# V-projection start-up: the schedule of the last weight piece for the first six token blocks, and the draining of their PSUM accumulators

A Trainium2 kernel in raw Bass for eight cores, reviewed for correctness before it was run.

## The reference

~~~python
import numpy as np
import jax
import jax.numpy as jnp
def _softmax(x, axis=-1):
    return jax.nn.softmax(x, axis=axis)
def _gelu(x):
    return jax.nn.gelu(x, approximate=True)
def _silu(x):
    return jax.nn.silu(x)
def _sigmoid(x):
    return jax.nn.sigmoid(x)
def _layernorm(x, axis=-1, eps=1e-5):
    m = jnp.mean(x, axis=axis, keepdims=True)
    v = jnp.var(x, axis=axis, keepdims=True)
    return (x - m) / jnp.sqrt(v + eps)
def _scatter_add(tgt, idx, src, axis=0):
    return tgt.at[idx].add(src)
def _segment_sum(src, seg, n):
    return jax.ops.segment_sum(src, seg, n)
kernel_name = 'mk_recurrent_d1_jaxref_4096_6a0637'
def setup_inputs(seed: int = 0):
    np.random.seed(seed)
    _w = jnp.asarray
    def _L0_attn_setup():
        import math
        import jax, jax.numpy as jnp
        import numpy as np
        B, T, E = (2, 2048, 4096)
        H, HKV = (32, 8)
        DH = E // H
        G = H // HKV
        ROPE_THETA = 500000.0
        ROPE_FACTOR = 32.0
        HI_FREQ_FACTOR = 4.0
        LO_FREQ_FACTOR = 1.0
        ORIG_CTX = 8192
        def _rope_cos_sin(t_len):
            inv_freq = 1.0 / ROPE_THETA ** (jnp.arange(0, DH, 2, dtype=jnp.float32) / DH)
            wavelen = 2.0 * math.pi / inv_freq
            cut_lo = ORIG_CTX / HI_FREQ_FACTOR
            cut_hi = ORIG_CTX / LO_FREQ_FACTOR
            inv_freq = jnp.where(wavelen > cut_hi, inv_freq / ROPE_FACTOR, inv_freq)
            smooth = (ORIG_CTX / wavelen - LO_FREQ_FACTOR) / (HI_FREQ_FACTOR - LO_FREQ_FACTOR)
            smoothed = (1.0 - smooth) * inv_freq / ROPE_FACTOR + smooth * inv_freq
            is_medium = ~(wavelen < cut_hi) & ~(wavelen > cut_lo)
            inv_freq = jnp.where(is_medium, smoothed, inv_freq)
            pos = jnp.arange(t_len, dtype=jnp.float32)
            freqs = pos[:, None] * inv_freq[None, :]
            emb = jnp.concatenate([freqs, freqs], axis=-1)
            return (jnp.cos(emb), jnp.sin(emb))
        def _rotate_half(x):
            x1, x2 = jnp.split(x, 2, axis=-1)
            return jnp.concatenate([-x2, x1], axis=-1)
        key = jax.random.key(seed)
        kx, kq, kk, kv, ko = jax.random.split(key, 5)
        w = lambda k, shape: jax.random.normal(k, shape, jnp.float32) * 0.02
        return {'x': jax.random.normal(kx, (B, T, E), jnp.float32), 'Wq': w(kq, (E, E)), 'Wk': w(kk, (HKV * DH, E)), 'Wv': w(kv, (HKV * DH, E)), 'Wo': w(ko, (E, E))}
    _L0_attn_in = _L0_attn_setup()
    def _L0_ffn_setup():
        import jax, jax.numpy as jnp
        import numpy as np
        ALPHA = 32
        R = 16
        SCALING = ALPHA / R
        key = jax.random.key(seed)
        k1, k2, k3, k4 = jax.random.split(key, 4)
        B_, S, D = (4, 2048, 4096)
        H, r, O = (8, R, 4096)
        x = jax.random.normal(k1, (B_, S, D), dtype=jnp.float32)
        A = jax.random.normal(k2, (H, r, D), dtype=jnp.float32) * 0.02
        Bm = jax.random.normal(k3, (H, O, r), dtype=jnp.float32) * 0.02
        Wr = jax.random.normal(k4, (H, D), dtype=jnp.float32) * 0.02
        br = jnp.zeros((H,), dtype=jnp.float32)
        return {'x': x, 'A': A, 'B': Bm, 'Wr': Wr, 'br': br}
    _L0_ffn_in = _L0_ffn_setup()
    _d = {
        "L0_attn_x": _L0_attn_in["x"],
        "L0_attn_Wq": _L0_attn_in["Wq"],
        "L0_attn_Wk": _L0_attn_in["Wk"],
        "L0_attn_Wv": _L0_attn_in["Wv"],
        "L0_attn_Wo": _L0_attn_in["Wo"],
        "L0_ffn_A": _L0_ffn_in["A"],
        "L0_ffn_B": _L0_ffn_in["B"],
        "L0_ffn_Wr": _L0_ffn_in["Wr"],
        "L0_ffn_br": _L0_ffn_in["br"],
    }
    _x0 = _d["L0_attn_x"]
    _d["L0_attn_x"] = jax.random.normal(jax.random.fold_in(jax.random.key(seed), 1), (8, 2048, 4096), dtype=_x0.dtype)
    del _x0
    return _d
def reference(L0_attn_x, L0_attn_Wq, L0_attn_Wk, L0_attn_Wv, L0_attn_Wo, L0_ffn_A, L0_ffn_B, L0_ffn_Wr, L0_ffn_br):
    def _L0_attn_ref(x, Wq, Wk, Wv, Wo):
        import math
        import jax, jax.numpy as jnp
        import numpy as np
        B, T, E = (2, 2048, 4096)
        H, HKV = (32, 8)
        DH = E // H
        G = H // HKV
        ROPE_THETA = 500000.0
        ROPE_FACTOR = 32.0
        HI_FREQ_FACTOR = 4.0
        LO_FREQ_FACTOR = 1.0
        ORIG_CTX = 8192
        def _rope_cos_sin(t_len):
            inv_freq = 1.0 / ROPE_THETA ** (jnp.arange(0, DH, 2, dtype=jnp.float32) / DH)
            wavelen = 2.0 * math.pi / inv_freq
            cut_lo = ORIG_CTX / HI_FREQ_FACTOR
            cut_hi = ORIG_CTX / LO_FREQ_FACTOR
            inv_freq = jnp.where(wavelen > cut_hi, inv_freq / ROPE_FACTOR, inv_freq)
            smooth = (ORIG_CTX / wavelen - LO_FREQ_FACTOR) / (HI_FREQ_FACTOR - LO_FREQ_FACTOR)
            smoothed = (1.0 - smooth) * inv_freq / ROPE_FACTOR + smooth * inv_freq
            is_medium = ~(wavelen < cut_hi) & ~(wavelen > cut_lo)
            inv_freq = jnp.where(is_medium, smoothed, inv_freq)
            pos = jnp.arange(t_len, dtype=jnp.float32)
            freqs = pos[:, None] * inv_freq[None, :]
            emb = jnp.concatenate([freqs, freqs], axis=-1)
            return (jnp.cos(emb), jnp.sin(emb))
        def _rotate_half(x):
            x1, x2 = jnp.split(x, 2, axis=-1)
            return jnp.concatenate([-x2, x1], axis=-1)
        b, t, _ = x.shape
        q = (x @ Wq.T).reshape(b, t, H, DH).transpose(0, 2, 1, 3)
        k = (x @ Wk.T).reshape(b, t, HKV, DH).transpose(0, 2, 1, 3)
        v = (x @ Wv.T).reshape(b, t, HKV, DH).transpose(0, 2, 1, 3)
        cos, sin = _rope_cos_sin(t)
        cos = cos.astype(x.dtype)[None, None]
        sin = sin.astype(x.dtype)[None, None]
        q = q * cos + _rotate_half(q) * sin
        k = k * cos + _rotate_half(k) * sin
        qg = q.reshape(b, HKV, G, t, DH)
        scores = jnp.einsum('bhgtd,bhkd->bhgtk', qg.astype(jnp.float32), k.astype(jnp.float32)) / math.sqrt(DH)
        causal = jnp.tril(jnp.ones((t, t), dtype=bool))
        scores = jnp.where(causal[None, None, None], scores, jnp.finfo(jnp.float32).min)
        attn = jax.nn.softmax(scores, axis=-1).astype(x.dtype)
        ctx = jnp.einsum('bhgtk,bhkd->bhgtd', attn, v)
        out = ctx.reshape(b, H, t, DH).transpose(0, 2, 1, 3).reshape(b, t, E)
        return out @ Wo.T
    def _L0_ffn_ref(x, A, B, Wr, br):
        import jax, jax.numpy as jnp
        import numpy as np
        ALPHA = 32
        R = 16
        SCALING = ALPHA / R
        H = A.shape[0]
        router_logits = jnp.einsum('bsd,hd->bsh', x, Wr) + br
        scores = H * jax.nn.softmax(router_logits, axis=-1)
        low = jnp.einsum('bsd,hrd->bshr', x, A)
        out = jnp.einsum('bshr,hor,bsh->bso', low, B, scores)
        return SCALING * out
    x = L0_attn_x
    xn = _layernorm(x, axis=-1)
    s = _L0_attn_ref(xn, L0_attn_Wq, L0_attn_Wk, L0_attn_Wv, L0_attn_Wo)
    g = _silu(_L0_ffn_ref(xn, L0_ffn_A, L0_ffn_B, L0_ffn_Wr, L0_ffn_br))
    x = x + s * g
    return x
~~~

## The kernel before

This version failed with a data race:

~~~text
RaceCondition: Single-core race (core 0)
READ(big_43) without proper synchronization with prior op WRITE(big_43) which is Activation instruction #44, but this READ is only synchronized with Activation instructions through #43.
Prior Instruction I-25493 : ACT TensorCopy out=[dt.bfloat16@big_43_set+28800:[[65536, 128], [512, 8], [1, 128]]] in=[dt.bfloat16@C1_set:[[1024, 128], [1, 1024]]]  update:S[tr_ev]++1
Current Instruction I-2185 :  PE Matmult out=[dt.float32@S1_set+512:[[1024, 128], [1, 512]]] in=[dt.bfloat16@wv_61_set+14336:[[16384, 128], [1, 512]], dt.bfloat16@big_43_set+30848:[[65536, 128], [1, 128]]] start_tensor_calc=False stop_tensor_calc=False tile_size=(128, 128) tile_position=(0, 0) 
~~~

Parts that the change does not touch are left out, as marked.

~~~python
import math
import numpy as np
from contextlib import ExitStack
import concourse.bass as bass
import concourse.mybir as mybir
from concourse.bass_utils import run_bass_kernel_spmd
F32 = mybir.dt.float32
BF16 = mybir.dt.bfloat16
AF = mybir.ActivationFunctionType
ALU = mybir.AluOpType
AX = mybir.AxisListType
CSHIFT = 12.0
ISQ = 1.0 / math.sqrt(128.0)
LN_EPS = 1e-5
T, E, HKV, GQ = 2048, 4096, 8, 4
NEC = E // 128
TBL = T // 128
TCH = T // 512
NJ = T // 128
NS = HKV * GQ
LAG = 2
NXS = 8
AWN = 136
NVB = 6
UNITS = [("v", 0, tb) for tb in range(TBL)]
UNITS += [("k", 0, tc) for tc in range(TCH)] + [("q", 0, tc) for tc in range(TCH)]
UNITS += [("v", 1, tb) for tb in range(TBL)]
U_V0, U_K0, U_Q0, U_V1 = 0, TBL, TBL + TCH, TBL + 2 * TCH
U_Q1 = 2 * TBL + 2 * TCH
N_DENSE = 1
UNITS += [("q", 1, tc) for tc in range(TCH)]
HEAD_UNITS = {0: list(range(U_Q1 + N_DENSE, U_Q1 + TCH))}
# ... lines 33 to 40 left out
NU = len(UNITS)
# ... lines 42 to 48 left out
SLICES = [("k", 0), ("q", 0), ("a", 0), ("q", 1)]
# ... lines 50 to 54 left out
SIDX = {s: i for i, s in enumerate(SLICES)}
UEND = {}
# ... lines 57 to 61 left out
PIECES = sl_pieces(("k", 0)) + sl_pieces(("q", 0))
# ... lines 63 to 65 left out
N_A = len(PIECES)
HEAD_CASTS = {}
# ... lines 68 to 85 left out
N_H = len(PIECES)
PIECES += [("b", 0, 2), ("b", 0, 3)]
N_B = len(PIECES)
for _eb in range(2, NEC):
    PIECES += sl_pieces(("o", _eb))
PIDX = {p: i for i, p in enumerate(PIECES)}
# ... lines 92 to 104 left out
TILES = []
# ... lines 106 to 113 left out
NT = len(TILES)
PR, MK, LASTP, D_AT = [], [], {}, {}
# ... lines 116 to 125 left out
LAST_OF = {n: ck for ck, n in LASTP.items()}
H_FIRST = {}
# ... lines 128 to 134 left out
PLACE = [place(n) for n in range(NT)]
EXPR = {"A": (128, 1024), "B": (256, 640), "F": (0, 1024)}
# ... lines 137 to 142 left out
FILL, U_SLOT = [], {}
# ... lines 144 to 152 left out
U_AT = {}
for _u, _n in U_SLOT.items():
    U_AT[_n] = _u
OUNITS = [(eb, tc) for eb in range(NEC) for tc in range(TCH)]
NO = len(OUNITS)
O_END = {eb: TCH * (eb + 1) for eb in range(NEC)}
NOF = 2
OFILL = [[] for _ in range(NT + LAG)]
# ... lines 161 to 164 left out
def build_nc():
# ... lines 166 to 184 left out
    with ExitStack() as ctx:
        BASE = (nc.sbuf_base + 31) // 32 * 32
        ST = BASE + 131072
        R = ST + 8192
        CN = R + 71680
        def at(name, off, cols, dt):
            return nc.alloc_sbuf_tensor_at(name, [128, cols], dt, offset=off)
        def sem(name):
            return ctx.enter_context(nc.semaphore(name))
# ... lines 194 to 233 left out
        C_EPS, C_SH, C_MV, C_LN, C_RS, C_NM = 0, 1, 2, 6, 8, 10
        S = [ctx.enter_context(nc.psum_tensor("S%d" % i, [128, 1024], F32)) for i in range(2)]
        P = [ctx.enter_context(nc.psum_tensor("P%d" % i, [128, 512], F32)) for i in range(2)]
        C = [ctx.enter_context(nc.psum_tensor("C%d" % i, [128, 512], F32)) for i in range(2)]
# ... lines 238 to 240 left out
        def vbank(u):
            return sbank(u - 2) if 2 <= u < NVB else P[u % 2][:, :]
        def obank(u):
            return P[u % 6][:, :] if u % 6 < 2 else sbank(u % 6 - 2)
# ... lines 245 to 308 left out
        def _(sp):
# ... lines 310 to 342 left out
                    load_wv(tb + 2)
            sp.wait_ge(nv, 3 * 14 + 2)
            for p in range(N_A):
                load_piece(p)
            sp.wait_ge(pj_mm, U_V1 + TBL)
            sp.wait_ge(v_st[0], 16 * VST[U_V0 + 14])
            sp.wait_ge(v_st[1], 16 * VST[U_V0 + 15])
            sp.dma_start(out=vb[0][:, :], in_=vscr[0, :, :]).then_inc(v_ld[0], 16)
            load_piece(N_A)
            sp.wait_ge(lt_ev, TBL)
            sp.dma_start(out=lowd[:, :], in_=lowt[:, :]).then_inc(lw_st, 16)
            def load_last(tc):
                sp.wait_ge(ct_st[tc % 2], 16 * (2 * (NS - 1) + tc // 2 + 1))
                if tc == 0:
                    sp.wait_ge(pj_mm, NU)
                o = tc * NEC * 512 + (NS - 2) * 512
                sp.dma_start(out=big[:, o:o + 1024], in_=ctxs[tc, :, (NS - 2) * 512:NS * 512]
                             ).then_inc(b2_ld[tc], 16)
            for n in range(NT + 1):
                if n and TILES[n - 1][1] == "D":
                    hg, _, tq, _ = TILES[n - 1]
                    ck = 4 * hg + tq
                    sp.wait_ge(cx_d, ck + 1)
                    sp.dma_start(out=ctxs[tq, :, hg * 512:(hg + 1) * 512], in_=ctst[ck % 2][:, :]
                                 ).then_inc(ct_st[ck % 2], 16)
                    if hg == NS - 1:
                        if tq:
                            load_last(tq - 1)
                        if tq == 3:
                            load_last(3)
                if n == NT:
                    break
                ph, pi = PLACE[n]
                if (ph, pi) in HEAD_CASTS:
                    p = HEAD_CASTS[(ph, pi)] + 1
                    if p < N_H:
                        load_piece(p)
                if ph % GQ == 1 and pi == 5 and ph // GQ + 1 < HKV:
                    h = ph // GQ + 1
                    if h >= 2:
                        sp.wait_ge(pv_mm, PR[H_FIRST[GQ * (h - 1)]])
                    if h == 4:
                        sp.wait_ge(v_st[0], 16 * VST[U_V1 + 14])
                        sp.wait_ge(v_st[1], 16 * VST[U_V1 + 15])
                    sp.dma_start(out=vb[h % 2][:, :], in_=vscr[h, :, :]).then_inc(v_ld[h % 2], 16)
                if (ph, pi) == (NS - 3, 9):
                    sp.wait_ge(pv_mm, PR[H_FIRST[NS - GQ]])
                    sp.wait_ge(lw_st, 16)
                    sp.dma_start(out=lows[:, :], in_=lowd[:, :]).then_inc(lw_ld, 16)
            def load_xr(u):
                eb, tc = OUNITS[u]
                if u >= 4:
                    sp.wait_ge(o_add, u - 3)
                sp.dma_start(out=xr[u % 4][:, :], in_=xT[eb * 128:(eb + 1) * 128, tc * 512:(tc + 1) * 512]
                             ).then_inc(xr_ld[u % 4], 16)
            def store_out(u):
                eb, tc = OUNITS[u]
                sp.wait_ge(o_add, u + 1)
                sp.dma_start(out=outT[eb * 128:(eb + 1) * 128, tc * 512:(tc + 1) * 512], in_=ob[u % 4][:, :]
                             ).then_inc(o_st[u % 4], 16)
            sp.wait_ge(rope_d, ROPED[NU - 1])
            sp.wait_ge(sc_mm, NT)
            for u in range(3):
                load_xr(u)
            load_piece(N_H)
            sp.wait_ge(hl_d, 4 * NS)
            load_piece(N_H + 1)
            for p in range(N_B, N_B + 4):
                load_piece(p)
            for u in range(NO):
                if u:
                    store_out(u - 1)
                if u + 3 < NO:
                    load_xr(u + 3)
                if u >= 4:
                    p = N_B + u
                    if p < len(PIECES):
                        load_piece(p)
            store_out(NO - 1)
            for s in range(4):
                sp.wait_ge(o_st[s], 16 * (NO // 4))
        @blk.tensor
        def _(pe):
            def transposes(tb, qq):
                k = 4 * tb + qq
                if qq < 3:
                    pe.wait_ge(nv, 3 * tb + qq + 1)
                else:
                    pe.wait_ge(na, tb + 1)
                if k >= 2:
                    pe.wait_ge(tr_ev, k - 1)
                for cc in range(8):
                    mm = pe.transpose(Cb[k % 2][:, cc * 128:(cc + 1) * 128],
                                      xn[qq][:, cc * 128:(cc + 1) * 128], idb[:])
                mm.then_inc(tr_mm)
            def v_piece(tb, i):
                u = U_V0 + tb
                if i % 2 == 0:
                    pe.wait_ge(tr_ev, 4 * tb + i // 2 + 1)
                pe.wait_ge(wv_c, i + 1)
                for c in range(4 * i, 4 * i + 4):
                    mm = pe.matmul(vbank(u), bigb(tb, c), wv[:, c * 512:(c + 1) * 512],
                                   start=(c == 0), stop=(c == NEC - 1))
                if i == 7:
                    mm.then_inc(pj_mm)
            def v_part(u, qq):
                _, half, tb = UNITS[u]
                if qq == 0:
                    pe.wait_ge(pj_ev, u - 1)
                for c in range(8 * qq, 8 * qq + 8):
                    if half == 1 and tb == 0 and c % 2 == 0:
                        pe.wait_ge(w_cast, PIDX[("v", 1, c // 2)] + 1)
                    mm = pe.matmul(P[u % 2][:, :], bigb(tb, c), wv[:, c * 512:(c + 1) * 512],
                                   start=(c == 0), stop=(c == NEC - 1))
                if qq == 3:
                    mm.then_inc(pj_mm)
            def qk_mm(u, c):
                kind, n, tc = UNITS[u]
                i = SIDX[(kind, n)]
                if c == 0:
                    pe.wait_ge(pj_ev, u - 1)
                if tc == 0 and c % 8 == 0:
                    pe.wait_ge(w_cast, PIDX[(kind, n, c // 8)] + 1)
                mm = pe.matmul(P[u % 2][:, :], wb[i % 2][:, c * 128:(c + 1) * 128], bigc(tc, c),
                               start=(c == 0), stop=(c == NEC - 1))
                if c == NEC - 1:
                    mm.then_inc(pj_mm)
            pe.wait_ge(c_cast, 2)
            for tb in range(2):
                for qq in range(4):
                    transposes(tb, qq)
            for i in range(4):
                for tb in range(2):
                    v_piece(tb, i)
            for tb in range(2, NVB):
                for qq in range(4):
                    transposes(tb, qq)
                    if qq:
                        for i in range(2 * qq - 2, min(2 * qq, tb + 2)):
                            v_piece(tb, i)
                for t in range(tb + 1):
                    v_piece(t, tb + 2)
            for tb in range(NVB, TBL + 1):
                for qq in range(4):
                    if tb > NVB:
                        pe.wait_ge(tr_ev, 4 * (tb - 1) + qq + 1)
                        v_part(U_V0 + tb - 1, qq)
                    if tb < TBL:
                        transposes(tb, qq)
            for u in range(U_K0, U_V1):
                for c in range(NEC):
                    qk_mm(u, c)
            for tb in range(TBL):
                for qq in range(4):
                    v_part(U_V1 + tb, qq)
            def low_t(tb):
                pe.wait_ge(lb_d, tb + 1)
                if tb >= 2:
                    pe.wait_ge(lt_ev, tb - 1)
                pe.transpose(Cb[tb % 2][:, 0:128], lowb[tb % 4][:, :], idb[:]).then_inc(lt_mm)
            for tb in range(TBL):
                if tb >= 4:
                    pe.wait_ge(lb_d, tb - 3)
                for c in range(NEC):
                    if tb == 0:
                        pe.wait_ge(w_cast, PIDX[("a", 0, (c * AWN + AWN - 1) // 1024)] + 1)
                    mm = pe.matmul(sbank(tb % 4)[:, 0:AWN], bigb(tb, c), wb[0][:, c * AWN:(c + 1) * AWN],
                                   start=(c == 0), stop=(c == NEC - 1))
                mm.then_inc(aw_mm)
                if tb >= 3:
                    low_t(tb - 3)
            for u in range(U_Q1, U_Q1 + N_DENSE):
                for c in range(NEC):
                    qk_mm(u, c)
            for tb in range(TBL - 3, TBL):
                low_t(tb)
            def o_part(u, c):
                eb, tc = OUNITS[u]
                if c == 0:
                    if u < NOF:
                        pe.wait_ge(pj_ev, NU - 1 + u)
                    elif u < 6:
                        pe.wait_ge(act_d, NT)
                    else:
                        pe.wait_ge(o_mul, u - 5)
                if tc == 0 and c % 8 == 0:
                    pe.wait_ge(w_cast, PIDX[("o", eb, c // 8)] + 1)
                if eb == 0 and c == 0:
                    pe.wait_ge(b_ld[tc], 16)
                if eb == 0 and c == NS - 2:
                    pe.wait_ge(b2_ld[tc], 16)
                mm = pe.matmul(obank(u), wb[SIDX[("o", eb)] % 2][:, c * 128:(c + 1) * 128], bigc(tc, c),
                               start=(c == 0), stop=(c == NEC - 1))
                if c == NEC - 1:
                    mm.then_inc(o_mm)
            def scores(n):
                hg, kd, tq, f = TILES[n]
                h, ck = hg // GQ, 4 * hg + tq
                if n < 2:
                    pe.wait_ge(lb_d, TBL)
                else:
                    pe.wait_ge(act_d, n - 1)
                if kd == "D":
                    pe.wait_ge(hl_d, ck + 1)
                    pe.matmul(S[n % 2][:, 0:512], ones[:], hi[:, :], start=True, stop=False)
                    pe.matmul(S[n % 2][:, 0:512], ones[:], lo[:, :], start=False, stop=True
                              ).then_inc(sc_mm)
                else:
                    if kd == "A":
                        pe.wait_ge(rope_d, ROPED[UEND[("q", hg)] - TCH + tq])
                        pe.wait_ge(rope_d, ROPED[UEND[("k", h)] - TCH + tq])
                    for j, o, w, t0 in parts(kd, tq, f):
                        mm = pe.matmul(S[n % 2][:, o:o + w], kb[h % 2][:, j * 128:(j + 1) * 128],
                                       qb[hg % 2][:, tq * 512 + t0:tq * 512 + t0 + w],
                                       start=True, stop=True)
                    mm.then_inc(sc_mm)
            for n in range(NT + LAG):
                if n < NT - 1:
                    scores(n)
                fl = FILL[n]
                for u, c in fl[:len(fl) // 2]:
                    qk_mm(u, c)
                for u, c in OFILL[n][:len(OFILL[n]) // 2]:
                    o_part(u, c)
                m = n - LAG
                if m >= 0 and TILES[m][1] != "D":
                    hg, kd, tq, f = TILES[m]
                    h, ck = hg // GQ, 4 * hg + tq
                    if kd == "A":
                        if ck >= 2:
                            pe.wait_ge(cx_d, ck - 1)
                        else:
                            pe.wait_ge(lt_ev, TBL)
                        if tq == 0 and hg % GQ == 0:
                            pe.wait_ge(v_ld[h % 2], 16 * (h // 2 + 1))
                    pe.wait_ge(act_d, m + 1)
                    if kd in "AB":
                        pe.wait_ge(mk_d, MK[m])
                    for j, o, w, t0 in parts(kd, tq, f):
                        mm = pe.matmul(C[ck % 2][:, t0:t0 + w], vb[h % 2][:, j * 128:(j + 1) * 128],
                                       pT[PR[m] % 4][:, o:o + w], start=(j == 4 * tq),
                                       stop=(m == LASTP[ck] and j == parts(kd, tq, f)[1][0]))
                    mm.then_inc(pv_mm)
                for u, c in fl[len(fl) // 2:]:
                    qk_mm(u, c)
                for u, c in OFILL[n][len(OFILL[n]) // 2:]:
                    o_part(u, c)
            scores(NT - 1)
            def gate(u):
                eb, tc = OUNITS[u]
                if u >= 2:
                    pe.wait_ge(g_act, u - 1)
                else:
                    pe.wait_ge(cx_d, 4 * NS - 1 + u)
                pe.matmul(C[u % 2][:, :], bcb[eb // 16][:, eb % 16 * 128:eb % 16 * 128 + 128],
                          lows[:, tc * 512:(tc + 1) * 512], start=True, stop=True).then_inc(g_mm)
            pe.wait_ge(lw_ld, 16)
            pe.wait_ge(w_cast, PIDX[("b", 0, 1)] + 1)
            gate(0)
            for u in range(NOF):
                for c in range(NS - 2, NEC):
                    o_part(u, c)
            gate(1)
            for u in range(NOF, NO):
                for c in range(NEC):
                    if c == NEC // 2:
                        if u == TCH * 16:
                            pe.wait_ge(w_cast, PIDX[("b", 0, 3)] + 1)
                        gate(u)
                    o_part(u, c)
        @blk.vector
        def _(v):
            def cast_piece(p):
                kind, n, q = PIECES[p]
                s = p_slot(p)
                if p == N_H:
                    v.wait_ge(w_cast, N_H)
                if q == 0 and (kind, n) in SIDX:
                    i = SIDX[(kind, n)]
                    if i <= 1:
                        v.wait_ge(na, TBL)
                    if i >= 2:
                        k2, n2 = SLICES[i - 2]
                        if k2 == "a":
                            v.wait_ge(aw_mm, TBL)
                        elif k2 == "o":
                            v.wait_ge(o_mm, O_END[n2])
                        else:
                            v.wait_ge(pj_mm, UEND[(k2, n2)])
                if kind == "cos" and q == 0:
                    v.wait_ge(tr_mm, 4 * TBL)
                if kind == "v" and q == 0:
                    v.wait_ge(pj_mm, U_V0 + TBL)
                v.wait_ge(w_ld[s], 16 * P_SEQ[p])
                w = pwidth(kind, q)
# ... lines 638 to 681 left out
                                    sml[:, rs:rs + 1], ALU.subtract, ALU.mult).then_inc(nv)
                    if tb + 1 < TBL:
                        stats(tb + 1, qq)
                if tb + 1 < TBL:
                    stats(tb + 1, 3)
            for p in range(PIDX[("v", 1, 0)]):
                cast_piece(p)
            v.wait_ge(w_cast, PIDX[("sin", 0, 1)] + 1)
            for k in range(8):
                rope(U_K0 + k)
                cast_piece(PIDX[("v", 1, 2 * k)])
                cast_piece(PIDX[("v", 1, 2 * k + 1)])
            for p in range(PIDX[("a", 0, 0)], N_A):
                cast_piece(p)
            for tb in range(TBL + 1):
                if tb < TBL:
                    b = tb % 2
                    v.wait_ge(aw_mm, tb + 1)
                    v.tensor_tensor(lg[b][:, :], sbank(tb % 4)[:, 128:136], brr[:, :], ALU.add).then_inc(rt_lg)
                    v.wait_ge(rt_lg, tb + 1)
                    v.reduce_max(rtv[:, b:b + 1], lg[b][:, :], axis=AX.X, negate=True).then_inc(rt_mx)
                if tb:
                    t = tb - 1
                    b = t % 2
                    v.wait_ge(rt_ex, t + 1)
                    v.reciprocal(rtv[:, 4 + b:5 + b], rtv[:, 2 + b:3 + b]).then_inc(rt_rc)
                    v.wait_ge(rt_rc, t + 1)
                    if t >= 2:
                        v.wait_ge(lb_d, t - 1)
                    v.tensor_scalar(sc8[b][:, :], ex[b][:, :], rtv[:, 4 + b:5 + b], 8.0,
                                    ALU.mult, ALU.mult).then_inc(rt_sc)
                    v.wait_ge(rt_sc, t + 1)
                    if t >= 4:
                        v.wait_ge(lt_mm, t - 3)
                    v.tensor_tensor(lowb[t % 4].rearrange("p (h r) -> p h r", r=16),
                                    sbank(t % 4)[:, 0:128].rearrange("p (h r) -> p h r", r=16),
                                    sc8[b][:, :].unsqueeze(2).broadcast_to([128, 8, 16]), ALU.mult).then_inc(lb_d)
            for u in range(U_Q1, U_Q1 + N_DENSE):
                rope(u)
            for n in range(NT + 1):
                if n and TILES[n - 1][1] == "D":
                    hg, _, tq, _ = TILES[n - 1]
                    ck = 4 * hg + tq
                    v.wait_ge(rd_d, ck + 1)
                    v.wait_ge(pv_mm, PR[LASTP[ck]] + 1)
                    if ck >= 2:
                        v.wait_ge(ct_st[ck % 2], 16 * (ck // 2))
                    v.tensor_tensor(ctst[ck % 2][:, :], C[ck % 2][:, :], rd[:, :], ALU.mult).then_inc(cx_d)
                if n < NT and TILES[n][1] != "D":
                    hg, kd, tq, f = TILES[n]
                    ck = 4 * hg + tq
                    sa = sacc[ck % 2]
                    p = pT[PR[n] % 4]
                    if kd == "A":
                        if ck >= 2:
                            v.wait_ge(hl_d, ck - 1)
                        v.memset(sa[:, 0:128], 0.0)
                        v.wait_ge(mk_d, MK[n])
                        v.tensor_copy(sa[:, 128:1024], p[:, 128:1024]).then_inc(sum_d)
                    elif kd == "B":
                        v.wait_ge(mk_d, MK[n])
                        v.wait_ge(sum_d, PR[n])
                        v.tensor_tensor(sa[:, 256:512], sa[:, 256:512], p[:, 256:512], ALU.add)
                        v.tensor_tensor(sa[:, 896:1024], sa[:, 896:1024], p[:, 512:640], ALU.add).then_inc(sum_d)
                    else:
                        v.wait_ge(act_d, n + 1)
                        v.wait_ge(sum_d, PR[n])
                        v.tensor_tensor(sa[:, :], sa[:, :], p[:, :], ALU.add).then_inc(sum_d)
                    if n in LAST_OF:
                        v.wait_ge(sum_d, PR[n] + 1)
                        v.tensor_tensor(sa[:, 0:512], sa[:, 0:512], sa[:, 512:1024], ALU.add).then_inc(cb_d)
                        v.wait_ge(cb_d, ck + 1)
                        if ck:
                            v.wait_ge(sc_mm, D_AT[ck - 1] + 1)
                            v.wait_ge(hl_d, ck)
                        v.tensor_copy(hi[:, :], sa[:, 0:512]).then_inc(h_d)
                        v.wait_ge(h_d, ck + 1)
                        v.tensor_tensor(lo[:, :], sa[:, 0:512], hi[:, :], ALU.subtract).then_inc(hl_d)
                if n >= 4 and n - 4 in U_AT:
                    rope(U_AT[n - 4])
            v.wait_ge(hl_d, 4 * NS)
            v.wait_ge(cx_d, 4 * NS)
            for u in range(NO):
                v.wait_ge(o_mm, u + 1)
                v.wait_ge(g_act, u + 1)
                if u >= 4:
                    v.wait_ge(o_st[u % 4], 16 * (u // 4))
                v.tensor_tensor(ob[u % 4][:, :], obank(u), gs[u % 4][:, :], ALU.mult).then_inc(o_mul)
                if u == 1:
                    for p in range(N_H, N_B):
                        cast_piece(p)
                if u >= 3:
                    p = N_B + (u - 3)
                    if p < len(PIECES):
                        cast_piece(p)
        @blk.scalar
        def _(a):
            a.preload_act_table_set("natural_log_exp_and_others")
            def evac(u):
                if u >= 2:
                    if UNITS[u - 2][0] == "v":
                        a.wait_ge(v_st[u % 2], 16 * VST[u - 2])
                    else:
                        a.wait_ge(rope_d, ROPED[u - 2])
                a.wait_ge(pj_mm, u + 1)
                a.copy(ev[u % 2][:, :], vbank(u)).then_inc(pj_ev)
            def store_v(u):
                _, half, tb = UNITS[u]
                a.wait_ge(pj_ev, u + 1)
                a.dma_start(out=vscr[4 * half:4 * half + 4, :, tb * 128:(tb + 1) * 128].rearrange("h p d -> p h d"),
                            in_=ev[u % 2].rearrange("p (h d) -> p h d", d=128)).then_inc(v_st[u % 2], 16)
            def norm_scale(tb):
                b = tb % 2
                a.wait_ge(mv_d, tb + 1)
                a.activation(sml[:, C_LN + b:C_LN + b + 1], sml[:, C_MV + 2 * b + 1:C_MV + 2 * b + 2], AF.Ln,
                             bias=sml[:, C_EPS:C_EPS + 1], scale=1.0).then_inc(ln_d)
                a.wait_ge(ln_d, tb + 1)
                a.activation(sml[:, C_RS + b:C_RS + b + 1], sml[:, C_LN + b:C_LN + b + 1], AF.Exp,
                             bias=0.0, scale=-0.5).then_inc(rs_d)
            def norm_quarter(tb):
                b = tb % 2
                a.wait_ge(nm_d, tb + 1)
                if tb:
                    a.wait_ge(tr_mm, 4 * tb)
                a.activation(xn[3][:, :], xs[(4 * tb + 3) % NXS][:, :], AF.Identity,
                             bias=sml[:, C_NM + b:C_NM + b + 1], scale=sml[:, C_RS + b:C_RS + b + 1]).then_inc(na)
            norm_scale(0)
            norm_quarter(0)
            for tb in range(TBL):
                for qq in range(4):
                    if qq == 2 and tb + 1 < TBL:
                        norm_scale(tb + 1)
                    k = 4 * tb + qq
                    a.wait_ge(tr_mm, k + 1)
                    if k == 32:
                        a.wait_ge(wv_c, 8)
                    o = (tb // 4) * NEC * 512 + qq * 8 * 512
                    dst = big[:, o:o + 4096].rearrange("p (c t) -> p c t", t=512)
                    a.copy(dst[:, :, (tb % 4) * 128:(tb % 4) * 128 + 128],
                           Cb[k % 2].rearrange("p (c t) -> p c t", t=128)).then_inc(tr_ev)
                if tb + 1 < TBL:
                    norm_quarter(tb + 1)
                if tb == NVB - 1:
                    for u in range(U_V0, U_V0 + NVB):
                        evac(u)
                        store_v(u)
                if tb > NVB:
                    evac(U_V0 + tb - 1)
                    store_v(U_V0 + tb - 1)
            evac(U_V0 + TBL - 1)
            store_v(U_V0 + TBL - 1)
            for u in range(U_K0, U_V1):
                evac(u)
            for u in range(U_V1, U_V1 + TBL):
                evac(u)
                store_v(u)
            def low_evac(tb):
                a.wait_ge(lt_mm, tb + 1)
                a.copy(lowt[:, tb * 128:(tb + 1) * 128], Cb[tb % 2][:, 0:128]).then_inc(lt_ev)
            for tb in range(TBL):
                b = tb % 2
                a.wait_ge(rt_mx, tb + 1)
                if tb >= 2:
                    a.wait_ge(lb_d, tb - 1)
                a.activation(ex[b][:, :], lg[b][:, :], AF.Exp, bias=rtv[:, b:b + 1], scale=1.0,
                             accum_out=rtv[:, 2 + b:3 + b]).then_inc(rt_ex)
                if tb >= 3:
                    low_evac(tb - 3)
            for u in range(U_Q1, U_Q1 + N_DENSE):
                evac(u)
            for tb in range(TBL - 3, TBL):
                low_evac(tb)
            for n in range(NT + 1):
                if n < NT:
                    hg, kd, tq, f = TILES[n]
                    ck = 4 * hg + tq
                    a.wait_ge(sc_mm, n + 1)
                    if kd == "D":
                        if ck:
                            a.wait_ge(cx_d, ck)
                        a.activation(rd[:, :], S[n % 2][:, 0:512], AF.Ln, bias=0.0, scale=1.0).then_inc(act_d)
                        a.wait_ge(act_d, n + 1)
                        a.activation(rd[:, :], rd[:, :], AF.Exp, bias=0.0, scale=-1.0).then_inc(rd_d)
                    else:
                        if PR[n] >= 4:
                            a.wait_ge(pv_mm, PR[n] - 3)
                            a.wait_ge(sum_d, PR[n] - 3)
                        e0, e1 = EXPR[kd]
                        a.activation(pT[PR[n] % 4][:, e0:e1], S[n % 2][:, e0:e1], AF.Exp,
                                     bias=sml[:, C_SH:C_SH + 1], scale=ISQ).then_inc(act_d)
                if n and n - 1 in U_AT:
                    u = U_AT[n - 1]
                    evac(u)
                    if UNITS[u][0:2] == ("q", NS - 1):
                        tc = UNITS[u][2]
                        if tc == 0:
                            a.wait_ge(ct_st[0], 16 * 2 * (NS - 2))
                            a.wait_ge(ct_st[1], 16 * 2 * (NS - 2))
                        o = tc * NEC * 512
                        a.dma_start(out=big[:, o:o + (NS - 2) * 512], in_=ctxs[tc, :, 0:(NS - 2) * 512]
                                    ).then_inc(b_ld[tc], 16)
            a.wait_ge(pv_mm, PR[NT - 1])
            a.wait_ge(sum_d, PR[NT - 1])
            a.preload_act_table_set("silu_and_others")
            for u in range(NO):
                a.wait_ge(g_mm, u + 1)
                if u >= 4:
                    a.wait_ge(o_mul, u - 3)
                a.activation(gs[u % 4][:, :], C[u % 2][:, :], AF.Silu, bias=0.0, scale=2.0).then_inc(g_act)
        @blk.gpsimd
        def _(g_):
            for i in range(8):
                g_.wait_ge(wv_ld[i], 16)
                g_.tensor_copy(wv[:, i * 2048:(i + 1) * 2048], wvst[:, i * 2048:(i + 1) * 2048]).then_inc(wv_c)
            def cast_piece(p):
                kind, n, q = PIECES[p]
                if p == N_A:
                    g_.wait_ge(w_cast, N_A)
                if q == 0 and (kind, n) in SIDX:
                    k2, n2 = SLICES[SIDX[(kind, n)] - 2]
                    if k2 == "a":
                        g_.wait_ge(aw_mm, TBL)
                    else:
                        g_.wait_ge(pj_mm, UEND[(k2, n2)])
                g_.wait_ge(w_ld[0], 16 * P_SEQ[p])
                g_.tensor_copy(pdst(p), st[0][:, :]).then_inc(w_cast)
            for n in range(NT):
                hg, kd, tq, f = TILES[n]
                if kd in "AB":
                    p = pT[PR[n] % 4]
                    o, s = (128, 384) if kd == "A" else (256, 256)
                    g_.wait_ge(act_d, n + 1)
                    d = p[:, o:o + 2 * s].rearrange("p (k t) -> p k t", t=s)[:, :, 0:128]
                    g_.tensor_tensor(d, d, cm2.rearrange("p (k t) -> p k t", t=128), ALU.mult).then_inc(mk_d)
                if PLACE[n] in HEAD_CASTS:
                    g_.wait_ge(act_d, n + 1)
                    cast_piece(HEAD_CASTS[PLACE[n]])
            for u in range(NO):
                g_.wait_ge(o_mul, u + 1)
                g_.wait_ge(xr_ld[u % 4], 16 * (u // 4 + 1))
                g_.tensor_add(ob[u % 4][:, :], ob[u % 4][:, :], xr[u % 4][:, :]).then_inc(o_add)
    return nc
def _rope_tables(T):
    DH, theta, factor, hi_f, lo_f, orig = 128, 500000.0, 32.0, 4.0, 1.0, 8192
    i = np.arange(0, DH, 2, dtype=np.float64)
    inv = 1.0 / theta ** (i / DH)
    wav = 2.0 * math.pi / inv
    cut_lo, cut_hi = orig / hi_f, orig / lo_f
    inv = np.where(wav > cut_hi, inv / factor, inv)
    smooth = (orig / wav - lo_f) / (hi_f - lo_f)
    smoothed = (1.0 - smooth) * inv / factor + smooth * inv
    is_med = ~(wav < cut_hi) & ~(wav > cut_lo)
    inv = np.where(is_med, smoothed, inv)
    pos = np.arange(T, dtype=np.float64)
    fr = pos[:, None] * inv[None, :]
    emb = np.concatenate([fr, fr], axis=1).T
    sin = np.sin(emb)
    sin[64:128] = -sin[64:128]
    return [np.ascontiguousarray(np.cos(emb).astype(np.float32)),
            np.ascontiguousarray(sin.astype(np.float32))]
def _tiles(w, n):
    return np.ascontiguousarray(w.reshape(n, 128, NEC, 128).transpose(0, 3, 2, 1).reshape(n, 128, E))
def make_inputs(x, Wq, Wk, Wv, Wo, A, B, Wr, br):
    f = np.float32
    cos, sin = _rope_tables(T)
    aw = np.concatenate([np.asarray(A, f).reshape(128, E), np.asarray(Wr, f)], axis=0)
    shared = dict(
        wq4=_tiles(np.asarray(Wq, f), NS),
        wk4=_tiles(np.asarray(Wk, f), HKV),
        wo4=_tiles(np.asarray(Wo, f), NEC),
        wv4=np.ascontiguousarray(np.asarray(Wv, f).reshape(2, 512, NEC, 128).transpose(0, 3, 2, 1)
                                 .reshape(2, 128, NEC * 512)),
        awr=np.ascontiguousarray(aw.reshape(AWN, NEC, 128).transpose(2, 1, 0).reshape(128, NEC * AWN)),
        bcat=np.ascontiguousarray(np.asarray(B, f).transpose(0, 2, 1).reshape(128, E)),
        br=np.ascontiguousarray(np.broadcast_to(np.asarray(br, f).reshape(1, 8), (128, 8))),
        cosf=cos, sinf=sin,
        identf=np.eye(128, dtype=f),
        cmaskf=np.ascontiguousarray(np.tile(
            (np.arange(128)[:, None] <= np.arange(128)[None, :]).astype(f), (1, 2))),
    )
    in_maps = []
    for b in range(x.shape[0]):
        m = dict(shared)
        m["x_tok"] = np.ascontiguousarray(np.asarray(x[b], f))
        m["xT"] = np.ascontiguousarray(np.asarray(x[b], f).T)
        in_maps.append(m)
# ... lines 968 to 978 left out
~~~

## The change

The first six token blocks accumulate the V projection in six PSUM banks while the weights arrive in eight pieces. The change gives block 5 its piece 6 after its own transposes. It spreads piece 7 of all six blocks over the four transpose quarters of block 6. On the scalar engine the six evacuations no longer run as one burst after block 5. They are interleaved one per transpose copy from copy 25 on, so that transposes, matmuls and evacuations overlap.

~~~diff
--- before.py
+++ after.py
@@ -479,17 +479,23 @@
                     transposes(tb, qq)
                     if qq:
                         for i in range(2 * qq - 2, min(2 * qq, tb + 2)):
                             v_piece(tb, i)
-                for t in range(tb + 1):
-                    v_piece(t, tb + 2)
+                for i in range(6, tb + 2):
+                    v_piece(tb, i)
+                if tb + 2 < 7:
+                    for t in range(tb + 1):
+                        v_piece(t, tb + 2)
             for tb in range(NVB, TBL + 1):
                 for qq in range(4):
                     if tb > NVB:
                         pe.wait_ge(tr_ev, 4 * (tb - 1) + qq + 1)
                         v_part(U_V0 + tb - 1, qq)
                     if tb < TBL:
                         transposes(tb, qq)
+                    if tb == NVB:
+                        for t in ((0, 1), (2, 3), (4,), (5,))[qq]:
+                            v_piece(t, 7)
             for u in range(U_K0, U_V1):
                 for c in range(NEC):
                     qk_mm(u, c)
             for tb in range(TBL):
@@ -818,14 +824,13 @@
                     o = (tb // 4) * NEC * 512 + qq * 8 * 512
                     dst = big[:, o:o + 4096].rearrange("p (c t) -> p c t", t=512)
                     a.copy(dst[:, :, (tb % 4) * 128:(tb % 4) * 128 + 128],
                            Cb[k % 2].rearrange("p (c t) -> p c t", t=128)).then_inc(tr_ev)
+                    if 4 * NVB < k <= 4 * NVB + NVB:
+                        evac(U_V0 + k - 4 * NVB - 1)
+                        store_v(U_V0 + k - 4 * NVB - 1)
                 if tb + 1 < TBL:
                     norm_quarter(tb + 1)
-                if tb == NVB - 1:
-                    for u in range(U_V0, U_V0 + NVB):
-                        evac(u)
-                        store_v(u)
                 if tb > NVB:
                     evac(U_V0 + tb - 1)
                     store_v(U_V0 + tb - 1)
             evac(U_V0 + TBL - 1)
~~~

## The check

The check is the build for the chip, then a run in the instruction-level simulator with its race detector on. The run must end, and the outputs must be finite and agree with the reference within bounds. The ways it can end:

A. it passes
B. a data race: two accesses to the same memory (SBUF, PSUM or DRAM) that nothing orders, a PSUM bank conflict among them
C. a semaphore race: a wait that different increments can meet, or an increment or clear that is not ordered with a wait and can change what the wait sees
D. deadlock or hang: instructions wait on each other for ever, whether the build finds the cycle, the simulator stops, or the run times out
E. NaN or inf turns up in an output or on the way
F. wrong values: finite, but they differ from the reference by more than the check allows
G. a read of memory that was never written or still holds another tile's data, or an access out of bounds
H. the build refuses the kernel: no space, an operand or instruction that the hardware rules do not allow, or a check of the builder such as low-precision accumulation
I. the chip stops the program with an error

## The review, before the run

**Piece coverage (PE).** Blocks 0 and 1 run pieces 0–3 first. Block 2 runs 0–3, then piece 4 for t=0..2. Block 3 runs 0–4, then piece 5 for t=0..3. Block 4 runs 0–5, then piece 6 for t=0..4. Block 5 runs 0–5, and the new `range(6, tb + 2)` adds piece 6. For tb=2..4 that range is empty. Piece 7 for t=0..5 runs in the `tb == NVB` trip. Each block gets pieces 0..7 once and in order, so `start` and `stop` are right.

**The reported race.** The old code skipped `v_piece(5, 6)`. That call carries the wait `tr_ev >= 4*5 + 3 + 1 = 24`, so `v_piece(5, 7)` read quarter 3 of block 5 with no wait behind it. The new code issues piece 6 first, and PE order covers piece 7. This race is closed.

**PSUM banks.** Units 0 and 1 use P[0] and P[1], and units 2–5 use the four S halves. The transposes use the C banks. `evac(u)` waits `pj_mm >= u + 1`, which the last matmul of that unit increments, so ACT never reads a bank that PE is still filling. The PSUM page's rule on sharing a bank and quadrant is kept here.

**ev and v_st.** `evac(2)` waits `v_st[0]` for the store of unit 0 before it overwrites `ev[0]`. `store_v` waits `pj_ev >= u + 1`. Both are safe.

**Transpose slots.** `transposes` waits `tr_ev >= k - 1` for the two Cb slots. This is unchanged and correct.

**Cross waits between PE and ACT.** This is the place that deserves the least trust. ACT now runs `evac(k - 25)` after the copy for k, for k=25..30. That is evac(0) at k=25, evac(1) at 26, evac(2) at 27, evac(3) at 28, evac(4) at 29 and evac(5) at 30. Each copy starts with `a.wait_ge(tr_mm, k + 1)`.

PE in the tb=6 trip:
- It runs transposes k=24, then pieces (0,7) and (1,7).
- It runs k=25, then (2,7) and (3,7).
- It runs k=26, then (4,7).
- It runs k=27, then (5,7).
- At the end `tr_mm = 28` and `pj_mm = 6`. The waits here (`tr_ev` up to 26, `na >= 7`) can all be met.

PE in the tb=7 trip, qq=0:
- `pe.wait_ge(tr_ev, 4 * (tb - 1) + qq + 1)` needs 25, which is met.
- `v_part(U_V0 + 6, 0)` then runs `pe.wait_ge(pj_ev, u - 1)`, so it needs `pj_ev >= 5`, that is evac(0) to evac(4).
- `transposes(7, 0)`, k=28, comes only after this call in PE order.

ACT meanwhile:
- It finishes k=27 and evac(2), which leaves `pj_ev = 3`.
- It runs `norm_quarter(7)`, whose `tr_mm >= 28` is met.
- It then waits at k=28 for `tr_mm >= 29`.

Only `transposes(7, 0)` can raise `tr_mm` to 29, and PE sits ahead of it waiting for `pj_ev >= 5`. Only ACT's `evac` raises `pj_ev`, and evac(3) and evac(4) lie behind k=28 and k=29. PE holds at 3 of 5 and ACT at 28 of 29, for ever. No other engine shown increments either semaphore.

The old burst put all six evacuations before k=24, so this wait could be met. The true need of `v_part(6, 0)` is only that P[0] be drained (`pj_ev >= 1`). The count `u - 1` assumes strict two-bank alternation and is stricter than the six-bank start requires. Draining at least units 0–4 by k=27, or loosening the wait for unit 6 (and unit 7 likewise), would break the cycle.

**Could something else fail earlier?** Everything before this point is either the old order or the additions checked above. Shapes and operands do not change, so a build refusal is unlikely. Numerics are not reached.

Chances: A 2%, B 3%, C 1%, D 92%, E 0.5%, F 0.5%, G 0.5%, H 0.5%, I 0%.

Forecast: D

## The result

The version deadlocked.

~~~text
DeadlockException: Deadlock detected!
simulate(): machine quiescent with 5 timeline(s) still parked — deadlock:
  core 0 I-19365: parked on SemWait { wait: SyncWait { sync_type: semaphore, id: 113, ant_name: Some("rs_d"), wait_mode: sem_ge_imm, wait_value: Some(9), wait_reg: None }, receive_overhead_ns: 11 }
  core 0 I-207: parked on SemWait { wait: SyncWait { sync_type: semaphore, id: 115, ant_name: Some("nv"), wait_mode: sem_ge_imm, wait_value: Some(25), wait_reg: None }, receive_overhead_ns: 0 }
  core 0 I-2236: parked on SemWait { wait: SyncWait { sync_type: semaphore, id: 134, ant_name: Some("pj_ev"), wait_mode: sem_ge_imm, wait_value: Some(5), wait_reg: None }, receive_overhead_ns: 12 }
  core 0 I-25531: parked on SemWait { wait: SyncWait { sync_type: semaphore, id: 117, ant_name: Some("tr_mm"), wait_mode: sem_ge_imm, wait_value: Some(29), wait_reg: None }, receive_overhead_ns: 4 }
  core 0 I-29961: parked on SemWait { wait: SyncWait { sync_type: semaphore, id: 153, ant_name: Some("act_d"), wait_mode: sem_ge_imm, wait_value: Some(1), wait_reg: None }, receive_overhead_ns: 8 }
  Core 0: ACT waits for PE, PE waits for ACT.
  Core 0: ACT is stuck at I-25531 (EventSemaphore, just before kernel.py:826): tr_mm (Sem117) is 28 and must be >= 29. PE I-2254 (Matmult, kernel.py:435) would add 1, but comes 18 instructions after I-2236, where PE is stuck; 35 more instructions would add to it.
  Core 0: PE is stuck at I-2236 (EventSemaphore, just before kernel.py:455): pj_ev (Sem134) is 3 and must be >= 5. ACT I-25535 (TensorCopy, kernel.py:793) would add 1, but comes 4 instructions after I-25531, where ACT is stuck; 188 more instructions would add to it.
  Core 0: PL is stuck at I-29961 (EventSemaphore, just before kernel.py:920): act_d (Sem153) is 0 and must be >= 1. ACT I-25911 (Activation, kernel.py:875) would add 1, but comes 380 instructions after I-25531, where ACT is stuck; 767 more instructions would add to it.
  Core 0: SP is stuck at I-207 (EventSemaphore, just before kernel.py:320): nv (Sem115) is 24 and must be >= 25. DVE I-19368 (TensorScalarPtr, kernel.py:687) would add 1, but comes 3 instructions after I-19365, where DVE is stuck; 23 more instructions would add to it.
  Core 0: DVE is stuck at I-19365 (EventSemaphore, just before kernel.py:681): rs_d (Sem113) is 8 and must be >= 9. ACT I-25548 (Activation, kernel.py:805) would add 1, but comes 17 instructions after I-25531, where ACT is stuck; 7 more instructions would add to it.
~~~

## The repair

A later version passed the same check. Against the failing version:

~~~diff
--- before.py
+++ after.py
@@ -442,19 +442,19 @@
                 pe.wait_ge(wv_c, i + 1)
                 for c in range(4 * i, 4 * i + 4):
                     mm = pe.matmul(vbank(u), bigb(tb, c), wv[:, c * 512:(c + 1) * 512],
                                    start=(c == 0), stop=(c == NEC - 1))
                 if i == 7:
                     mm.then_inc(pj_mm)
             def v_part(u, qq):
                 _, half, tb = UNITS[u]
                 if qq == 0:
-                    pe.wait_ge(pj_ev, u - 1)
+                    pe.wait_ge(pj_ev, u - NVB + 1 if u < NVB + 2 else u - 1)
                 for c in range(8 * qq, 8 * qq + 8):
                     if half == 1 and tb == 0 and c % 2 == 0:
                         pe.wait_ge(w_cast, PIDX[("v", 1, c // 2)] + 1)
                     mm = pe.matmul(P[u % 2][:, :], bigb(tb, c), wv[:, c * 512:(c + 1) * 512],
                                    start=(c == 0), stop=(c == NEC - 1))
                 if qq == 3:
                     mm.then_inc(pj_mm)
             def qk_mm(u, c):
                 kind, n, tc = UNITS[u]
~~~

## Why

The fault is two lines that no longer agree. PE's `pe.wait_ge(pj_ev, u - 1)` in `v_part` was left as it stood. The six evacuations that raise `pj_ev` moved into `if 4 * NVB < k <= 4 * NVB + NVB:`, one after each transpose copy on ACT.

With NVB = 6, `evac(k - 25)` follows the copies for k = 25 to 30. ACT's `tb = 6` trip holds k = 24 to 27, so it runs only `evac(0)`, `evac(1)` and `evac(2)`. That gives `pj_ev` = 3, the value in the report.

**PE order.** In its `tb = 7`, `qq = 0` step, PE first meets `v_part(U_V0 + 6, 0)`. Since `U_V0` is 0, this waits for `pj_ev >= 5`. That is I-2236, where PE is stuck. Eight matmuls, two waits and eight transposes follow. The last transpose is I-2254, 18 instructions later, and it would raise `tr_mm` to 29.

**ACT order.** After `norm_quarter(7)`, ACT meets `a.wait_ge(tr_mm, k + 1)` for k = 28, which needs 29. That is I-25531, where ACT is stuck. The copy, the two waits of `evac(3)` and its copy I-25535 come after it. `evac(4)` comes only after the next wait, for k = 29.

So PE waits for two `pj_ev` increments that lie behind ACT's wait. ACT waits for a `tr_mm` increment that lies behind PE's wait. The values stay at 3 and 28.

The other three engines are downstream:
- DVE wants `rs_d >= 9`. I-25548 would give it, and counting from I-25531 that is the Exp of `norm_scale(8)`.
- SP wants `nv`, which lies behind DVE's wait.
- GPSIMD wants `act_d`, which lies behind ACT's wait.

The old burst stood before k = 24 in ACT's order, so by the code a wait for 5 could be met there. No run shows that, because the old version stopped on its race first.

**The repair** is one line: `pe.wait_ge(pj_ev, u - NVB + 1 if u < NVB + 2 else u - 1)`. For unit 6 it asks for 1. ACT raises `pj_ev` to 3 before it comes to the wait for k = 28, so PE goes on to the transposes for k = 28 and ACT is freed.

This is a cure and leaves no hole in the ordering of the two P banks. Unit 6 writes `P[0]`, last filled by unit 0, because `vbank` sends units 2 to 5 to S. One evacuation is exactly what unit 6 needs. Unit 7 writes `P[1]`, last filled by unit 1, and asks for 2. From unit 8 on the P banks alternate, and `u - 1` is right again.

By the code, the smaller value for unit 7 was not needed to break the cycle. The old wait for 6 is met by `evac(5)`, after the copy for k = 30. The `tr_mm` that copy needs is raised in PE's `tb = 7` trip, and `v_part(U_V0 + 7, 0)` comes one trip later. No run of a version that loosens only unit 6 is shown.

The evidence does not settle what the interleaving gains in time.

## On a chip

The same cycle would hang a chip, because it rests only on in-order waits of two engines that no other engine shown can satisfy. The Trainium skill's "Debugging Trainium Hangs" page names an unsatisfiable set of semaphore waits as a usual cause of hangs. No chip run is shown.

## The review in hindsight

The review was right, and the report repeats its numbers: `pj_ev` 3 against 5 and `tr_mm` 28 against 29. The deciding step was to write out both engines around the boundary between `tb = 6` and `tb = 7`. It noted that "`transposes(7, 0)`, k=28, comes only after this call in PE order" and that "evac(3) and evac(4) lie behind k=28 and k=29".

It also separated what the wait counts from what the bank needs ("`pj_ev >= 1`"). That is the value the repair uses for unit 6.

Its finding that the earlier race was closed agrees with the later version, which keeps that reordering and passed.

## What to carry to other kernels

When increments of a semaphore are moved later in one engine's stream, list every wait on that semaphore in the other engines. For each one, count the value reached at that point of the code, then check that nothing the other side still needs lies behind the wait. A threshold such as `u - 1` encodes a buffer rotation. Where the start-up uses more banks than the steady state, derive the count from the last user of that bank. A short test is to write out both streams around the first trip in which the old and new schedules meet.
